# A change to a kernel

A Trainium2 kernel in raw Bass. Each change is traced through the code before it is run; then its result is given, and at the end why.

## The inputs

From the reference program:

~~~python
kernel_name = 'mk_sandwich_d1_jaxref_r8_1535c7'
~~~

The reference program's inputs, by name, type and shape:

~~~text
L0_attn_x: float32 [4, 512, 256]
L0_attn_q_project: float32 [2048, 256]
L0_attn_k_project: float32 [512, 256]
L0_attn_v_project: float32 [512, 256]
L0_attn_q_bias: float32 [2048]
L0_attn_k_bias: float32 [512]
L0_attn_v_bias: float32 [512]
L0_attn_o_project: float32 [256, 2048]
L0_attn_ln_weight: float32 [256]
L0_ffn_ln1_w: float32 [256]
L0_ffn_wq: float32 [256, 2048]
L0_ffn_wk: float32 [256, 512]
L0_ffn_wv: float32 [256, 512]
L0_ffn_wo: float32 [2048, 256]
L0_ffn_ln2_w: float32 [256]
L0_ffn_gate_w: float32 [256, 8]
L0_ffn_w1: float32 [8, 256, 1024]
L0_ffn_w2: float32 [8, 1024, 256]
L0_ffn_w3: float32 [8, 256, 1024]
~~~

## The kernel

This version passes the check below. Parts that the changes do not touch are left out, as marked.

~~~python
from contextlib import ExitStack
import concourse.bass as bass
from concourse import mybir
F32 = mybir.dt.float32
F32R = mybir.dt.float32r
BF16 = mybir.dt.bfloat16
I32 = mybir.dt.int32
U32 = mybir.dt.uint32
ALU = mybir.AluOpType
ACT = mybir.ActivationFunctionType
AX_X = mybir.AxisListType.X
P = 128
B, S, H = 4, 512, 256
T = B * S
TILES = T // P
KT = H // P
QT = S // P
G = 4
QROWS = 512
QTILES = QROWS // P
WROWS = QROWS + 2 * P
PROJ = WROWS // P
T_K, T_V = QTILES, QTILES + 1
STEPS = B * G
D1, D2 = 128, 64
E, F = 8, 1024
FT = F // P
TB = T // 512
LN_EPS = 1e-5
# ... lines 30 to 38 stand in the diff
            wb_in, ob_in, ln_in, gate_in, w1_in, w2_in, w3_in, out):
    with ExitStack() as ctx:
        def sb(name, shape, dt=F32, stack=ctx):
            return stack.enter_context(nc.sbuf_tensor(name, shape, dt))
        def sem(name):
            return ctx.enter_context(nc.semaphore(name))
        bank = [ctx.enter_context(nc.psum_tensor(f"bank{i}", [P, 512], F32)) for i in range(8)]
        score_bank, turn_bank, o_bank, x_bank = bank[0:4], bank[4:6], bank[6], bank[7]
# ... lines 47 to 52 stand in the diff
        causal = sb("causal", [P, P])
        identity_b = sb("identity_b", [P, P], BF16)
        causal_b = sb("causal_b", [P, P], BF16)
        iota_i = sb("iota_i", [P, TILES, E], I32)
# ... lines 57 to 62 stand in the diff
        root = sb("root", [P, TILES])
        inv1 = sb("inv1", [P, TILES])
        inv2 = sb("inv2", [P, TILES])
        scale = sb("scale", [P, TILES])
# ... lines 67 to 73 left out
        pick = sb("pick", [P, TILES, E])
        combine = sb("combine", [P, TILES, E])
# ... lines 76 to 95 stand in the diff
        negmax = sb("negmax", [P, N_PROB], stack=both)
# ... lines 97 to 104 stand in the diff
        w3_odd = sb("w3_odd", [P, KT, F])
        w2_odd = sb("w2_odd", [P, FT, H])
        gated = sb("gated", [P, N_GATED, S])
        rectified = sb("rectified", [P, 2, S])
# ... lines 109 to 113 left out
        acc_cleared = sem("acc_cleared")
# ... lines 115 to 127 left out
        down_done = sem("down_done")
        expert_added = sem("expert_added")
# ... lines 130 to 163 stand in the diff
            x_v = x_in.rearrange("(i p) h -> p i h", p=P)
            sp.dma_start(x[:, :, :], x_v).then_inc(x_loaded, 16)
            sp.dma_start(ln_w[:, :, :], ln_in).then_inc(tables_loaded, 16)
            sp.dma_start(bias[:, :, :], ba_in).then_inc(tables_loaded, 16)
            sp.dma_start(cosT[:, :], cos_in).then_inc(tables_loaded, 16)
# ... lines 169 to 176 stand in the diff
            def load_expert(e, par):
                sp.dma_start(w1_sb[par][:, :, :], w1_in[bass.ds(e * H, H), :]
                             .rearrange("(k p) n -> p k n", p=P)).then_inc(weights_loaded[par], 16)
                sp.dma_start(w3_sb[par][:, :, :], w3_in[bass.ds(e * H, H), :]
                             .rearrange("(k p) n -> p k n", p=P)).then_inc(weights_loaded[par], 16)
                sp.dma_start(w2_sb[par][:, :, :], w2_in[bass.ds(e * F, F), :]
                             .rearrange("(k p) n -> p k n", p=P)).then_inc(weights_loaded[par], 16)
            for ph in phases:
# ... lines 185 to 202 stand in the diff
                    sp.wait_ge(down_done, DOWN0 + FT * TB * (2 * pair + par + 1))
                    load_expert(2 * pair + par + 2, par)
            sp.wait_ge(out_ready, 1)
            sp.dma_start(out.rearrange("(i p) h -> p i h", p=P), x[:, :, :]).then_inc(stored, 16)
            sp.wait_ge(stored, 16)
        @block.gpsimd
        def _(pool):
            pool.memset(identity[:, :], 0.0).then_inc(acc_cleared, 1)
            pool.memset(causal[:, :], 0.0).then_inc(acc_cleared, 1)
            pool.wait_ge(acc_cleared, 2)
            pool.affine_select(out=identity[:, :], in_=identity[:, :], compare_op=ALU.not_equal, fill=1.0,
                               base=0, pattern=[[-1, P]], channel_multiplier=1).then_inc(consts_ready, 1)
            pool.affine_select(out=causal[:, :], in_=causal[:, :], compare_op=ALU.is_ge, fill=MASKED,
                               base=0, pattern=[[-1, P]], channel_multiplier=1).then_inc(consts_ready, 1)
# ... lines 217 to 237 stand in the diff
                for b in range(B):
                    pe.wait_ge(rows_ready, B * norm + b + 1)
                    for k in range(KT):
                        for i in range(QT):
                            mm = pe.transpose(bank[KT * b + k][:, i * P:(i + 1) * P],
                                              htok[:, QT * b + i, k * P:(k + 1) * P], identity[:, :])
                        mm.then_inc(rows_turned, 1)
# ... lines 245 to 266 stand in the diff
                    if u % ph.group == 0:
                        pe.wait_ge(c["q_ready"], QTILES * s + u // ph.group + 1)
                    if u == 0:
# ... lines 270 to 280 stand in the diff
                    q = u % QT
                    pe.wait_ge(c["norm_ready"], s * ph.units + u + 1)
                    pe.wait_ge(c["pt_ready"], s * ph.units + u + 1)
                    for k in range(q + 1):
# ... lines 285 to 345 stand in the diff
                turn_rows(ph.number)
                attention(ph)
            turn_rows(2)
            for i in range(TILES):
                for k in range(KT):
                    mm = pe.matmul(logit_bank[:, i * E:(i + 1) * E], hT[:, k, i * P:(i + 1) * P], gate_w[:, k, :],
                                   start=(k == 0), stop=(k == KT - 1))
            mm.then_inc(logits_ready, 1)
            pe.sem_inc(down_done, DOWN0)
            def expert_step(m, tb, par):
                def up(f):
                    pe.wait_ge(gated_ready, FT * m + f + 1)
                    for dst, w in ((up_bank[f % 2], w1_sb[par]), (lin_bank[f % 2], w3_sb[par])):
                        for k in range(KT):
                            mm = pe.matmul(dst[:, :], w[:, k, f * P:(f + 1) * P], hT[:, k, bass.ds(tb * 512, 512)],
                                           start=(k == 0), stop=(k == KT - 1))
                    mm.then_inc(up_ready, 1)
                def down(f):
                    if f == 0:
                        pe.wait_ge(expert_added, ADDED0 + m)
                    pe.wait_ge(gated_ready, GATED0 + FT * m + f + 1)
                    for q in range(QT):
                        mm = pe.matmul(down_bank[q // 2][:, (q % 2) * H:(q % 2 + 1) * H],
# ... lines 369 to 377 left out
            with pe.Fori(0, E // 2) as pair:
                for par in range(2):
                    with pe.Fori(0, TB) as tb:
                        pe.wait_ge(weights_loaded[par], 48 * (pair + 1))
                        expert_step((2 * pair + par) * TB + tb, tb, par)
        @block.scalar
        def _(act):
# ... lines 385 to 389 left out
            def take_rows(norm):
                if norm == 0:
                    act.wait_ge(tables_loaded, 5 * 16)
                for b in range(B):
                    for k in range(KT):
                        act.wait_ge(rows_turned, B * KT * norm + KT * b + k + 1)
                        act.activation(hT[:, k, b * S:(b + 1) * S], bank[KT * b + k][:, :], ACT.Copy,
                                       scale=ln_w[:, norm, k:k + 1]).then_inc(hT_ready, 1)
            def attention(ph):
# ... lines 399 to 442 stand in the diff
                    act.wait_ge(c["max_ready"], s * ph.units + u + 1)
                    act.wait_ge(c["pt_psum_ready"], s * ph.units + u + 1)
                    act.activation(probs[:, i, 0:w], score_bank[u % N_SCORE][:, 0:w], ACT.Exp,
                                   bias=negmax[:, i:i + 1], accum_out=rowsum[:, i:i + 1])\
                        .then_inc(c["probs_ready"], 1)
                def take_turned(s, u):
                    q = u % QT
                    j = u // ph.group
                    i = 0 if ph.first else u // QT % 2
                    act.wait_ge(c["pt_psum_ready"], PTPSUM0 + s * ph.units + u + 1)
                    if u % ph.group == 0:
                        act.wait_ge(c["o_psum_ready"], QTILES * s + j + 1)
# ... lines 455 to 475 stand in the diff
            attention(phases[0])
            for _ in range(3):
                root_of_square()
            take_rows(1)
            attention(phases[1])
# ... lines 481 to 492 left out
        def _(dve):
# ... lines 494 to 498 left out
            def moments(src):
                for i in range(TILES):
                    ins = dve.bn_stats(stats[:, i, :], src[:, i, :])
# ... lines 502 to 514 left out
            def scaled(dst, src, factor, sum_sem=None):
                for i in range(TILES):
                    ins = dve.tensor_scalar(dst[:, i, :], src[:, i, :], factor[:, i:i + 1], shift[:, i:i + 1],
                                            ALU.mult, ALU.add)
                    if sum_sem is not None and i % QT == QT - 1:
                        ins.then_inc(sum_sem, 1)
                if sum_sem is None:
                    link(ins)
            def times(dst, src, factor):
                for i in range(TILES):
                    ins = dve.tensor_scalar(dst[:, i, :], src[:, i, :], factor[:, i:i + 1], None, ALU.mult)
                    if i % QT == QT - 1:
                        ins.then_inc(rows_ready, 1)
            def norm_of_norm(eps):
                moments(x)
                inverse_root(inv1, var, LN_EPS)
                link(dve.tensor_tensor(scale[:, :], inv1[:, :], inv1[:, :], ALU.mult))
                link(dve.tensor_tensor(scale[:, :], scale[:, :], var, ALU.mult))
                inverse_root(inv2, scale[:, :], eps)
            def add_norm_of_acc():
# ... lines 535 to 537 left out
                scaled(acc, acc, inv1)
# ... lines 539 to 584 stand in the diff
                    dve.tensor_reduce(negmax[:, i:i + 1], score_bank[u % N_SCORE][:, 0:(u % QT + 1) * P], AX_X,
                                      ALU.max, negate=True).then_inc(c["max_ready"], 1)
                def normalise(s, u):
                    i = u % N_PROB
                    w = (u % QT + 1) * P
                    dve.wait_ge(c["probs_ready"], PROBS0 + s * ph.units + u + 1)
                    dve.reciprocal(rinv[:, i:i + 1], rowsum[:, i:i + 1]).then_inc(c["rinv_ready"], 1)
                    dve.wait_ge(c["rinv_ready"], s * ph.units + u + 1)
                    dve.tensor_scalar(probs[:, i, 0:w], probs[:, i, 0:w], rinv[:, i:i + 1], None, ALU.mult)\
# ... lines 594 to 626 stand in the diff
            minus_mean_times(scale)
            scaled(htok, x, scale, rows_ready)
            dve.wait_ge(acc_cleared, 3)
            attention(phases[0])
# ... lines 631 to 641 left out
            dve.sem_inc(gated_ready, GATED0)
            dve.sem_inc(expert_added, ADDED0)
# ... lines 644 to 712 left out
        "wa_in": np.concatenate([tiles("L0_attn_q_project", QROWS), tiles("L0_attn_k_project", P),
                                 tiles("L0_attn_v_project", P)], axis=2).reshape(G * H, WROWS),
# ... lines 715 to 735 left out
~~~

## The check

Each version is built for the chip and then run in the instruction-level simulator with its race detector on. The run must end, and the outputs must be finite and agree with the reference within bounds. A version can fail by a data race, a semaphore race, a deadlock, NaN or inf, wrong values, a read of memory that it has not written, or a refusal by the build. The simulator fills memory that was never written with NaN and refuses most reads of bytes that still belong to an earlier tile. The race detector takes semaphore waits and drains, with what follows from them, as order. Queue order serves between TensorE's matmuls and transposes, except in the row-tile case below; on another engine it does not order a compute instruction's write after an earlier compute instruction's read, whatever the distance. It also counts as data races, when nothing orders them, two engines on one PSUM bank and 32-partition quadrant, reads included; two matmuls from different row tiles of one tiling mode into one bank and quadrant; and two Pool instructions in which different Q7 cores both read or both write the same 16 partitions, the cores being counted from each operand's start partition. A wait on an engine's compute instruction covers its earlier compute instructions. Most reads of SBUF or PSUM bytes last written under another tensor's name are refused, padding included.

## Change 1, to the kernel above

~~~diff
--- before.py
+++ after.py
@@ -30,9 +30,10 @@
 RMS_A_EPS = 1e-6
 RMS_B_EPS = 1e-5
 MASKED = -1e30
-LAG = 3
+LAG = 4
+VALUES_LAG = 2
 N_SCORE = 4
-N_PROB = 4
+N_PROB = 8
 N_TURN = 2
 N_GATED = 4
 def program(nc, x_in, cos_in, sin_in, wa_in, ba_in, oa_in,
@@ -47,6 +48,10 @@
         up_bank, lin_bank, down_bank, logit_bank = bank[0:2], bank[2:4], bank[4:6], bank[6]
         x = sb("x", [P, TILES, H])
         acc = sb("acc", [P, TILES, H])
+        second_keys = ExitStack()
+        k_hi = sb("k_hi", [P, 2, 2, S], F32R, stack=second_keys)
+        k_lo = sb("k_lo", [P, 2, 2, S], F32R, stack=second_keys)
+        second_keys.close()
         htok = sb("htok", [P, TILES, H])
         hT = sb("hT", [P, KT, T])
         identity = sb("identity", [P, P])
@@ -57,6 +62,7 @@
         iota_e = sb("iota_e", [P, TILES, E])
         ln_w = sb("ln_w", [P, 3, KT])
         gate_w = sb("gate_w", [P, KT, E])
+        ones = sb("ones", [P, 1])
         stats = sb("stats", [P, TILES, 6])
         mv = sb("mv", [P, TILES, 2])
         square = sb("square", [P, TILES])
@@ -76,20 +82,20 @@
         both, first_only, second_only = ExitStack(), ExitStack(), ExitStack()
         cosT = sb("cosT", [P, S], stack=first_only)
         sinT = sb("sinT", [P, S], stack=first_only)
-        unroped = sb("unroped", [P, 2, S], stack=first_only)
         times_cos = sb("times_cos", [P, 2, S], stack=first_only)
         times_sin = sb("times_sin", [P, 2, S], stack=first_only)
         qT = sb("qT", [P, QTILES, S], stack=first_only)
+        kT = sb("kT", [P, 2, S], stack=first_only)
         first_only.close()
         w1_even = sb("w1_even", [P, KT, F])
         w3_even = sb("w3_even", [P, KT, F])
         w2_even = sb("w2_even", [P, FT, H])
         bias = sb("bias", [P, G, PROJ], stack=both)
-        w_qkv = sb("w_qkv", [P, KT, WROWS], stack=both)
+        w_qkv = sb("w_qkv", [P, 2, KT, WROWS], stack=both)
         w_o = sb("w_o", [P, QTILES, H], stack=both)
-        kT = sb("kT", [P, S], stack=both)
+        projected = sb("projected", [P, 2, S], stack=both)
         vT = sb("vT", [P, S], stack=both)
-        v = sb("v", [P, QT, P], stack=both)
+        v = sb("v", [P, 2, QT, P], stack=both)
         probs = sb("probs", [P, N_PROB, S], stack=both)
         probsT = sb("probsT", [P, 2, 2, QT, S], stack=both)
         oT = sb("oT", [P, QTILES, S], stack=both)
@@ -97,8 +103,6 @@
         rowsum = sb("rowsum", [P, N_PROB], stack=both)
         rinv = sb("rinv", [P, N_PROB], stack=both)
         q_hl = sb("q_hl", [P, 2 * QTILES, S], F32R, stack=second_only)
-        k_hi = sb("k_hi", [P, 2, S], F32R, stack=second_only)
-        k_lo = sb("k_lo", [P, 2, S], F32R, stack=second_only)
         second_only.close()
         both.close()
         w1_odd = sb("w1_odd", [P, KT, F])
@@ -130,34 +134,94 @@
         stored = sem("stored")
         out_ready = sem("out_ready")
         def attention_sems(tag):
-            names = ["w_loaded", "wo_loaded", "proj_psum_ready", "proj_evacuated", "cos_ready", "sin_ready",
-                     "q_ready", "k_ready", "q_high", "k_high", "v_psum_ready", "v_ready", "scores_ready",
-                     "max_ready", "probs_ready", "rinv_ready", "norm_ready", "pt_psum_ready", "pt_ready",
-                     "o_psum_ready", "oT_ready", "y_psum_ready", "y_added"]
+            names = ["w_loaded", "wo_loaded", "proj_psum_ready", "x_bank_empty", "cos_ready", "sin_ready",
+                     "high_ready", "q_ready", "k_ready", "v_psum_ready", "scores_ready", "max_ready", "probs_ready",
+                     "rinv_ready", "norm_ready", "pt_psum_ready", "pt_ready", "o_psum_ready", "o_bank_empty",
+                     "y_psum_ready"]
             return {n: sem(f"{n}_{tag}") for n in names}
         class Phase:
-            def __init__(self, number, head, w_dram, o_dram):
+            def __init__(self, number, head, w_dram, o_dram, slots):
                 self.number = number
                 self.first = number == 0
                 self.sems = attention_sems("ab"[number])
                 self.units = QROWS // head * QT
                 self.group = self.units // QTILES
                 self.w_dram, self.o_dram = w_dram, o_dram
-        phases = [Phase(0, D1, wa_in, oa_in), Phase(1, D2, wb_in, ob_in)]
+                self.slots = {u: list(ev) for u, ev in slots.items()}
+                for j in range(QTILES):
+                    u = (j + 1) * self.group - 1 + LAG + VALUES_LAG
+                    self.slots.setdefault(u % self.units, []).append(("values", j, -(u // self.units)))
+            def events(self, u, kind):
+                return [e for e in self.slots.get(u, []) if kinds[kind](e)]
+            def before(self, of, event, kind):
+                n = 0
+                for u in range(self.units):
+                    for e in self.slots.get(u, []):
+                        if e == event:
+                            return n
+                        n += kinds[kind](e) and e[2] in of
+                raise ValueError(event)
+            def per_step(self, of, kind):
+                return sum(kinds[kind](e) and e[2] in of for ev in self.slots.values() for e in ev)
+            def number_of(self, s, event, kind):
+                start = PROLOGUE[kind]
+                if isinstance(s, int) and s == 0:
+                    return start + self.before((0, 1), event, kind)
+                if isinstance(s, int) and s == STEPS - 1:
+                    of = (-1, 0)
+                elif isinstance(s, int) and s == STEPS:
+                    of = (-1,)
+                else:
+                    of = (-1, 0, 1)
+                full = self.per_step((-1, 0, 1), kind)
+                start += self.per_step((0, 1), kind)
+                if isinstance(s, int) and s == STEPS:
+                    return (start + full * (STEPS - 2) + self.per_step((-1, 0), kind)
+                            + self.before(of, event, kind))
+                return full * (s - 1) + start + self.before(of, event, kind)
+            def parity_of(self, s, parity, event):
+                return self.number_of(s if isinstance(s, int) else 2 - parity, event, "rotate") % 2
+            def two_before(self, s, event):
+                row = [e for u in sorted(self.slots) for e in self.events(u, "rotate")]
+                n = row.index(event)
+                _, t, d = row[n - 2]
+                d -= n < 2
+                return ("k_ready", s + d + 1) if t == T_K else ("q_ready", QTILES * (s + d) + t + 1)
+        kinds = {
+            "x": lambda e: e[0] in ("project", "output"),
+            "o": lambda e: e[0] in ("values", "turn_v"),
+            "project": lambda e: e[0] == "project",
+            "rotate": lambda e: e[0] == "project" and e[1] != T_V,
+        }
+        FIRST_TILES = (0, 1, 2, T_K, T_V)
+        PROLOGUE = {"x": 5, "o": 1, "project": 5, "rotate": 4}
+        phases = [
+            Phase(0, D1, wa_in, oa_in, {
+                0: [("project", 3, 0)], 2: [("project", T_K, 1)], 4: [("project", 0, 1)], 7: [("output", 0, -1)],
+                8: [("output", 1, -1)], 10: [("project", 1, 1)], 12: [("project", 2, 1)], 14: [("project", T_V, 1)],
+                15: [("turn_v", 0, 1)]}),
+            Phase(1, D2, wb_in, ob_in, {
+                0: [("project", 3, 0)], 2: [("project", T_K, 1)], 7: [("output", 0, -1)], 9: [("output", 1, -1)],
+                11: [("project", 0, 1)], 16: [("project", 1, 1)], 24: [("project", 2, 1)],
+                27: [("project", T_V, 1)], 31: [("turn_v", 0, 1)]}),
+        ]
         PROBS0, PTPSUM0, PT0, OPSUM0 = N_SCORE, N_PROB, N_TURN, 2
         GATED0, DOWN0 = 2, N_GATED
-        Y0, ADDED0 = 1, 1
-        def steps(eng, body):
-            with eng.Fori(0, STEPS - 1) as s:
-                body(s, False)
-            body(STEPS - 1, True)
-        def projection_slot(ph, u):
-            if u >= ph.units:
-                return 3 + u - ph.units
-            return u // ph.group if u % ph.group == ph.group - 1 and u // ph.group < 3 else None
-        def values_slot(ph, u):
-            n = u - LAG
-            return n // ph.group if n >= 0 and n % ph.group == ph.group - 1 else None
+        ADDED0 = 1
+        def steps(eng, slot, ph):
+            def step(s, parity, of, upto=ph.units):
+                for u in range(upto):
+                    slot(s, parity, u, of)
+            step(0, 0, (0, 1))
+            with eng.Fori(0, (STEPS - 2) // 2) as pair:
+                step(2 * pair + 1, 1, (-1, 0, 1))
+                step(2 * pair + 2, 0, (-1, 0, 1))
+            step(STEPS - 1, 1, (-1, 0))
+            step(STEPS, 0, (-1,), max(u for u, ev in ph.slots.items() if any(e[2] == -1 for e in ev)) + 1)
+        def unit_at(ph, s, u, back, of):
+            if u >= back:
+                return (s, u - back) if 0 in of else None
+            return (s - 1, ph.units + u - back) if -1 in of else None
         block = ctx.enter_context(nc.Block())
         @block.sync
         def _(sp):
@@ -169,8 +233,9 @@
             sp.dma_start(sinT[:, :], sin_in).then_inc(tables_loaded, 16)
             sp.dma_start(gate_w[:, :, :], gate_in.rearrange("(k p) e -> p k e", p=P)).then_inc(tables_loaded, 16)
             def load_w(ph, s):
-                sp.dma_start(w_qkv[:, :, :], ph.w_dram[bass.ds((s % G) * H, H), :]
-                             .rearrange("(k p) n -> p k n", p=P)).then_inc(ph.sems["w_loaded"], 16)
+                sp.dma_start(w_qkv[:, bass.ds(s % 2, 1), :, :].rearrange("p a k n -> p (a k) n"),
+                             ph.w_dram[bass.ds((s % G) * H, H), :].rearrange("(k p) n -> p k n", p=P))\
+                    .then_inc(ph.sems["w_loaded"], 16)
             def load_wo(ph, s):
                 sp.dma_start(w_o[:, :, :], ph.o_dram[bass.ds((s % G) * QROWS, QROWS), :]
                              .rearrange("(k p) n -> p k n", p=P)).then_inc(ph.sems["wo_loaded"], 16)
@@ -185,18 +250,21 @@
                 c = ph.sems
                 load_w(ph, 0)
                 load_wo(ph, 0)
+                load_w(ph, 1)
                 if not ph.first:
                     load_expert(0, 0)
-                sp.wait_ge(c["proj_psum_ready"], PROJ)
-                load_w(ph, 1)
-                with sp.Fori(0, STEPS - 2) as s:
-                    sp.wait_ge(c["proj_psum_ready"], PROJ * (s + 2))
+                last_tile = ("project", 3, 0)
+                sp.wait_ge(c["proj_psum_ready"], ph.number_of(0, last_tile, "project") + 1)
+                load_w(ph, 2)
+                with sp.Fori(1, STEPS - 2) as s:
+                    sp.wait_ge(c["proj_psum_ready"], ph.number_of(s, last_tile, "project") + 1)
                     load_w(ph, s + 2)
-                    sp.wait_ge(c["y_psum_ready"], 2 * (s + 1))
-                    load_wo(ph, s + 1)
-                sp.wait_ge(c["y_psum_ready"], 2 * (STEPS - 1))
-                load_wo(ph, STEPS - 1)
-                sp.wait_ge(c["y_added"], Y0 + 2 * STEPS)
+                    sp.wait_ge(c["y_psum_ready"], 2 * s)
+                    load_wo(ph, s)
+                for s in (STEPS - 2, STEPS - 1):
+                    sp.wait_ge(c["y_psum_ready"], 2 * s)
+                    load_wo(ph, s)
+                sp.wait_ge(c["x_bank_empty"], ph.number_of(STEPS, ("output", 1, -1), "x") + 1)
             load_expert(1, 1)
             with sp.Fori(0, E // 2 - 1) as pair:
                 for par in range(2):
@@ -217,21 +285,63 @@
             pool.iota(iota_i[:, :, :], pattern=[[0, TILES], [1, E]], base=0, channel_multiplier=0)\
                 .then_inc(consts_ready, 1)
             pool.memset(acc[:, :, :], 0.0).then_inc(acc_cleared, 1)
+            pool.memset(ones[:, :], 1.0).then_inc(acc_cleared, 1)
             pool.wait_ge(consts_ready, 3)
             pool.tensor_copy(identity_b[:, :], identity[:, :]).then_inc(small_ready, 1)
             pool.tensor_copy(causal_b[:, :], causal[:, :]).then_inc(small_ready, 1)
             pool.tensor_copy(iota_e[:, :, :], iota_i[:, :, :]).then_inc(small_ready, 1)
-            c = phases[0].sems
+            pool.wait_ge(acc_cleared, 4)
             pool.wait_ge(tables_loaded, 5 * 16)
-            def times_cosine(sp_, t):
-                pool.wait_ge(c["proj_evacuated"], PROJ * sp_ + t + 1)
-                pool.tensor_tensor(times_cos[:, t % 2, :], unroped[:, t % 2, :], cosT[:, :], ALU.mult)\
-                    .then_inc(c["cos_ready"], 1)
-            for t in range(T_K + 1):
-                times_cosine(0, t)
-            with pool.Fori(1, STEPS) as s:
-                for t in range(T_K + 1):
-                    times_cosine(s, t)
+            def attention(ph):
+                c = ph.sems
+                def take_projected(sp_, t, parity, i, x_number, number):
+                    pool.wait_ge(c["x_bank_empty"], x_number + 1)
+                    if ph.first:
+                        pool.tensor_tensor(times_cos[:, i, :], projected[:, i, :], cosT[:, :], ALU.mult)\
+                            .then_inc(c["cos_ready"], 1)
+                        return
+                    high_seen = number + 1
+                    if t < T_K:
+                        if not (isinstance(sp_, int) and sp_ == 0):
+                            pool.wait_ge(c["scores_ready"], (sp_ - 1) * ph.units + (t + 1) * ph.group)
+                        halves = (slice(0, D2), slice(D2, P))
+                        for n in range(2):
+                            part = projected[halves[n], i, :]
+                            ins = pool.tensor_tensor(q_hl[halves[n], 2 * t + n, :], part,
+                                                     ones[halves[n], 0:1].broadcast_to([D2, S]), ALU.mult)
+                        ins.then_inc(c["high_ready"], 1)
+                        pool.wait_ge(c["high_ready"], high_seen)
+                        for n in range(2):
+                            ins = pool.tensor_tensor(q_hl[halves[1 - n], 2 * t + n, :], projected[halves[n], i, :],
+                                                     q_hl[halves[n], 2 * t + n, :].bitcast(F32), ALU.subtract)
+                        ins.then_inc(c["q_ready"], 1)
+                        return
+                    buf = parity
+                    for kv in range(2):
+                        rows = slice(kv * D2, (kv + 1) * D2)
+                        for half in range(2):
+                            part = projected[rows, i, :]
+                            ins = pool.tensor_tensor(k_hi[half * D2:(half + 1) * D2, buf, kv, :], part,
+                                                     ones[rows, 0:1].broadcast_to([D2, S]), ALU.mult)
+                    ins.then_inc(c["high_ready"], 1)
+                    pool.wait_ge(c["high_ready"], high_seen)
+                    for kv in range(2):
+                        rows = slice(kv * D2, (kv + 1) * D2)
+                        for half in range(2):
+                            ins = pool.tensor_tensor(k_lo[half * D2:(half + 1) * D2, buf, kv, :],
+                                                     projected[rows, i, :], k_hi[rows, buf, kv, :].bitcast(F32),
+                                                     ALU.subtract)
+                    ins.then_inc(c["k_ready"], 1)
+                for n, t in enumerate(FIRST_TILES[:-1]):
+                    take_projected(0, t, 0, n % 2, n, n)
+                def slot(s, parity, u, of):
+                    for e in ph.events(u, "rotate"):
+                        if e[2] in of:
+                            take_projected(s + e[2], e[1], (parity + e[2]) % 2, ph.parity_of(s, parity, e),
+                                           ph.number_of(s, e, "x"), ph.number_of(s, e, "rotate"))
+                steps(pool, slot, ph)
+            attention(phases[0])
+            attention(phases[1])
         @block.tensor
         def _(pe):
             def turn_rows(norm):
@@ -245,22 +355,24 @@
                 pe.wait_ge(hT_ready, B * KT * (norm + 1))
             def attention(ph):
                 c = ph.sems
-                def project(sp_, t):
-                    if t == 0:
+                def project(sp_, t, parity, x_number):
+                    if x_number is not None:
+                        pe.wait_ge(c["x_bank_empty"], x_number)
+                    if t == T_K or (isinstance(sp_, int) and sp_ == 0):
                         pe.wait_ge(c["w_loaded"], 16 * (sp_ + 1))
-                    else:
-                        pe.wait_ge(c["proj_evacuated"], PROJ * sp_ + t)
                     b = sp_ // G
                     for k in range(KT):
-                        mm = pe.matmul(x_bank[:, :], w_qkv[:, k, t * P:(t + 1) * P],
+                        mm = pe.matmul(x_bank[:, :], w_qkv[:, parity, k, t * P:(t + 1) * P],
                                        hT[:, k, bass.ds(b * S, S)], start=(k == 0), stop=(k == KT - 1))
                     mm.then_inc(c["proj_psum_ready"], 1)
-                def turn_v(sp_):
-                    pe.wait_ge(c["proj_evacuated"], PROJ * (sp_ + 1))
+                def turn_v(x_number, o_number):
+                    pe.wait_ge(c["x_bank_empty"], x_number + 1)
+                    if o_number is not None:
+                        pe.wait_ge(c["o_bank_empty"], o_number)
                     for i in range(QT):
                         mm = pe.transpose(o_bank[:, i * P:(i + 1) * P], vT[:, i * P:(i + 1) * P], identity[:, :])
                     mm.then_inc(c["v_psum_ready"], 1)
-                def scores(s, u):
+                def scores(s, parity, u):
                     h, q = u // QT, u % QT
                     w = (q + 1) * P
                     dst = score_bank[u % N_SCORE]
@@ -270,11 +382,12 @@
                         pe.wait_ge(c["k_ready"], s + 1)
                     pe.wait_ge(c["probs_ready"], s * ph.units + u + 1)
                     if ph.first:
-                        pe.matmul(dst[:, 0:w], qT[:, h, q * P:w], kT[:, 0:w], start=True, stop=False)
+                        pe.matmul(dst[:, 0:w], qT[:, h, q * P:w], kT[:, parity, 0:w], start=True, stop=False)
                     else:
-                        kv = h // 4
-                        pe.matmul(dst[:, 0:w], q_hl[:, h, q * P:w], k_hi[:, kv, 0:w], start=True, stop=False)
-                        pe.matmul(dst[:, 0:w], q_hl[:, h, q * P:w], k_lo[:, kv, 0:w], start=False, stop=False)
+                        kv, wide = h // 4, max(w, 2 * P)
+                        for n, part in enumerate((k_hi, k_lo)):
+                            pe.matmul(dst[:, 0:wide], q_hl[:, h, q * P:w], part[:, parity, kv, 0:wide],
+                                      start=(n == 0), stop=False)
                     pe.matmul(dst[:, q * P:w], identity_b[:, :], causal_b[:, :], start=False, stop=True)\
                         .then_inc(c["scores_ready"], 1)
                 def turn(s, u):
@@ -285,61 +398,55 @@
                         mm = pe.transpose(turn_bank[u % N_TURN][:, k * P:(k + 1) * P],
                                           probs[:, u % N_PROB, k * P:(k + 1) * P], identity[:, :])
                     mm.then_inc(c["pt_psum_ready"], 1)
-                def values(s, j):
-                    if j == 0:
-                        pe.wait_ge(c["v_ready"], s + 1)
-                        pe.wait_ge(c["y_added"], Y0 + 2 * s)
-                    else:
-                        pe.wait_ge(c["oT_ready"], QTILES * s + j)
+                def values(s, parity, j, o_number):
+                    pe.wait_ge(c["o_bank_empty"], o_number)
                     pe.wait_ge(c["pt_ready"], PT0 + s * ph.units + (j + 1) * ph.group)
                     for k in range(QT):
                         if ph.first:
-                            mm = pe.matmul(o_bank[:, k * P:S], v[:, k, :], probsT[:, j % 2, 0, k, k * P:S],
+                            mm = pe.matmul(o_bank[:, k * P:S], v[:, parity, k, :], probsT[:, j % 2, 0, k, k * P:S],
                                            start=(k == 0), stop=(k == QT - 1))
                         else:
                             kv = j // 2
                             for i in range(2):
                                 mm = pe.matmul(o_bank[i * D2:(i + 1) * D2, k * P:S],
-                                               v[:, k, kv * D2:(kv + 1) * D2], probsT[:, j % 2, i, k, k * P:S],
-                                               start=(k == 0), stop=(k == QT - 1))
+                                               v[:, parity, k, kv * D2:(kv + 1) * D2],
+                                               probsT[:, j % 2, i, k, k * P:S], start=(k == 0), stop=(k == QT - 1))
                     mm.then_inc(c["o_psum_ready"], 1)
-                def output(s, i, dst):
+                def output(s, i, x_number, o_number):
+                    if i == 0:
+                        pe.wait_ge(c["wo_loaded"], 16 * (s + 1))
+                        pe.wait_ge(c["o_bank_empty"], o_number + 1)
+                    pe.wait_ge(c["x_bank_empty"], x_number)
                     for q in range(2 * i, 2 * i + 2):
                         for j in range(QTILES):
-                            mm = pe.matmul(dst[:, (q % 2) * H:(q % 2 + 1) * H], oT[:, j, q * P:(q + 1) * P],
+                            mm = pe.matmul(x_bank[:, (q % 2) * H:(q % 2 + 1) * H], oT[:, j, q * P:(q + 1) * P],
                                            w_o[:, j, :], start=(j == 0), stop=(j == QTILES - 1))
                     mm.then_inc(c["y_psum_ready"], 1)
                 pe.sem_inc(c["pt_psum_ready"], PTPSUM0)
                 pe.sem_inc(c["o_psum_ready"], OPSUM0)
-                for t in range(PROJ):
-                    project(0, t)
-                turn_v(0)
-                def body(s, last):
-                    for u in range(ph.units + LAG):
-                        if u < ph.units:
-                            scores(s, u)
-                        if u >= LAG:
-                            turn(s, u - LAG)
-                        t = projection_slot(ph, u)
-                        if t is not None and not last:
-                            if t == 0:
-                                pe.wait_ge(c["y_added"], Y0 + 2 * s)
-                            project(s + 1, t)
-                        j = values_slot(ph, u)
-                        if j is not None:
-                            values(s, j)
-                    pe.wait_ge(c["wo_loaded"], 16 * (s + 1))
-                    pe.wait_ge(c["oT_ready"], QTILES * (s + 1))
-                    if last:
-                        pe.wait_ge(c["y_added"], Y0 + 2 * s)
-                    else:
-                        pe.wait_ge(c["proj_evacuated"], PROJ * (s + 2))
-                    output(s, 0, x_bank)
-                    if not last:
-                        turn_v(s + 1)
-                        pe.wait_ge(c["v_ready"], s + 2)
-                    output(s, 1, o_bank)
-                steps(pe, body)
+                for n, t in enumerate(FIRST_TILES):
+                    project(0, t, 0, n if n else None)
+                turn_v(len(FIRST_TILES) - 1, None)
+                def slot(s, parity, u, of):
+                    if 0 in of and u < ph.units:
+                        scores(s, parity, u)
+                    back = unit_at(ph, s, u, LAG, of)
+                    if back:
+                        turn(*back)
+                    for e in ph.slots.get(u, []):
+                        kind, arg, d = e
+                        if d not in of:
+                            continue
+                        if kind == "project":
+                            project(s + d, arg, (parity + d) % 2, ph.number_of(s, e, "x"))
+                        elif kind == "turn_v":
+                            turn_v(ph.number_of(s, ("project", T_V, 1), "x"), ph.number_of(s, e, "o"))
+                        elif kind == "values":
+                            values(s + d, (parity + d) % 2, arg, ph.number_of(s, e, "o"))
+                        else:
+                            output(s + d, arg, ph.number_of(s, e, "x"),
+                                   ph.number_of(s, ("values", QTILES - 1, -1), "o"))
+                steps(pe, slot, ph)
             pe.wait_ge(consts_ready, 2)
             pe.wait_ge(small_ready, 2)
             for ph in phases:
@@ -399,44 +506,26 @@
                 c = ph.sems
                 act.sem_inc(c["probs_ready"], PROBS0)
                 act.sem_inc(c["pt_ready"], PT0)
-                def take_projection(sp_, t, is_first):
-                    act.wait_ge(c["proj_psum_ready"], PROJ * sp_ + t + 1)
+                def take_projection(sp_, t, i, number, before):
+                    act.wait_ge(c["proj_psum_ready"], number + 1)
                     if t == T_V:
-                        if not is_first:
-                            act.wait_ge(c["v_psum_ready"], sp_)
-                        if ph.first:
-                            act.activation(vT[:, :], x_bank[:, :], ACT.Identity,
-                                           bias=bias[:, bass.ds(sp_ % G, 1), t])\
-                                .then_inc(c["proj_evacuated"], 1)
-                        else:
-                            act.activation(vT[:, :], x_bank[:, :], ACT.Copy).then_inc(c["proj_evacuated"], 1)
-                        return
+                        dst = vT[:, :]
+                        before = ("v_psum_ready", sp_)
+                    else:
+                        dst = projected[:, i, :]
+                    if before[0] and not (isinstance(before[1], int) and before[1] == 0):
+                        act.wait_ge(c[before[0]], before[1])
                     if ph.first:
-                        if t >= 2:
-                            act.wait_ge(c["q_ready"], QTILES * sp_ + t - 1)
-                        elif not is_first:
-                            act.wait_ge(c["k_ready" if t == 0 else "q_ready"], (1 if t == 0 else QTILES) * sp_)
-                        act.activation(unroped[:, t % 2, :], x_bank[:, :], ACT.Identity,
-                                       bias=bias[:, bass.ds(sp_ % G, 1), t]).then_inc(c["proj_evacuated"], 1)
-                        return
-                    if t < T_K:
-                        if not is_first:
-                            act.wait_ge(c["scores_ready"], (sp_ - 1) * ph.units + (t + 1) * ph.group)
-                        act.activation(q_hl[0:D2, 2 * t, :], x_bank[0:D2, :], ACT.Copy, scale=D2 ** -0.5)
-                        act.activation(q_hl[D2:P, 2 * t + 1, :], x_bank[D2:P, :], ACT.Copy, scale=D2 ** -0.5)\
-                            .then_inc(c["q_high"], 1)
+                        ins = act.activation(dst, x_bank[:, :], ACT.Identity, bias=bias[:, bass.ds(sp_ % G, 1), t])
+                    elif t < T_K:
+                        ins = act.activation(dst, x_bank[:, :], ACT.Copy, scale=D2 ** -0.5)
                     else:
-                        if not is_first:
-                            act.wait_ge(c["scores_ready"], sp_ * ph.units)
-                        for kv in range(2):
-                            for half in range(2):
-                                ins = act.activation(k_hi[half * D2:(half + 1) * D2, kv, :],
-                                                     x_bank[kv * D2:(kv + 1) * D2, :], ACT.Copy)
-                        ins.then_inc(c["k_high"], 1)
-                def take_v(sp_):
+                        ins = act.activation(dst, x_bank[:, :], ACT.Copy)
+                    ins.then_inc(c["x_bank_empty"], 1)
+                def take_v(sp_, parity):
                     act.wait_ge(c["v_psum_ready"], sp_ + 1)
-                    act.activation(v[:, :, :], o_bank[:, :].rearrange("p (i d) -> p i d", i=QT), ACT.Copy)\
-                        .then_inc(c["v_ready"], 1)
+                    act.activation(v[:, parity, :, :], o_bank[:, :].rearrange("p (i d) -> p i d", i=QT), ACT.Copy)\
+                        .then_inc(c["o_bank_empty"], 1)
                 def exponentials(s, u):
                     w = (u % QT + 1) * P
                     i = u % N_PROB
@@ -455,21 +544,27 @@
                     act.activation(probsT[:, j % 2, i, 0:q + 1, q * P:(q + 1) * P],
                                    turn_bank[u % N_TURN][:, 0:(q + 1) * P].rearrange("p (k n) -> p k n", n=P),
                                    ACT.Copy).then_inc(c["pt_ready"], 1)
-                for t in range(PROJ):
-                    take_projection(0, t, True)
-                take_v(0)
-                def body(s, last):
-                    for u in range(ph.units + LAG):
-                        if u < ph.units:
-                            exponentials(s, u)
-                        if u >= LAG:
-                            take_turned(s, u - LAG)
-                        t = projection_slot(ph, u)
-                        if t is not None and not last:
-                            take_projection(s + 1, t, False)
-                    if not last:
-                        take_v(s + 1)
-                steps(act, body)
+                for n, t in enumerate(FIRST_TILES):
+                    take_projection(0, t, n % 2, n, ("q_ready", max(n - 1, 0)))
+                take_v(0, 0)
+                def slot(s, parity, u, of):
+                    if 0 in of and u < ph.units:
+                        exponentials(s, u)
+                    back = unit_at(ph, s, u, LAG, of)
+                    if back:
+                        take_turned(*back)
+                    for e in ph.slots.get(u, []):
+                        kind, arg, d = e
+                        if d not in of:
+                            continue
+                        if kind == "project" and arg == T_V:
+                            take_projection(s + d, arg, None, ph.number_of(s, e, "project"), None)
+                        elif kind == "project":
+                            take_projection(s + d, arg, ph.parity_of(s, parity, e), ph.number_of(s, e, "project"),
+                                            ph.two_before(s, e))
+                        elif kind == "turn_v":
+                            take_v(s + d, (parity + d) % 2)
+                steps(act, slot, ph)
             root_of_square()
             root_of_square()
             take_rows(0)
@@ -539,46 +634,20 @@
                 return dve.tensor_tensor(x[:, :, :], x[:, :, :], acc[:, :, :], ALU.add)
             def attention(ph):
                 c = ph.sems
-                def take_projection(sp_, t, is_first):
-                    if t == T_V:
-                        return
+                def rotate(sp_, t, parity, i, x_number, number):
                     queries = t < T_K
-                    def wait_unused():
-                        if not is_first:
-                            dve.wait_ge(c["scores_ready"], (sp_ - 1) * ph.units + (t + 1) * ph.group if queries
-                                        else sp_ * ph.units)
-                    if ph.first:
-                        i = t % 2
-                        dve.wait_ge(c["proj_evacuated"], PROJ * sp_ + t + 1)
-                        dve.tensor_tensor(times_sin[0:D1 // 2, i, :], unroped[D1 // 2:D1, i, :],
-                                          sinT[D1 // 2:D1, :], ALU.mult)
-                        dve.tensor_tensor(times_sin[D1 // 2:D1, i, :], unroped[0:D1 // 2, i, :],
-                                          sinT[0:D1 // 2, :], ALU.mult).then_inc(c["sin_ready"], 1)
-                        dve.wait_ge(c["sin_ready"], (T_K + 1) * sp_ + t + 1)
-                        dve.wait_ge(c["cos_ready"], (T_K + 1) * sp_ + t + 1)
-                        wait_unused()
-                        dst = qT[:, t, :] if queries else kT[:, :]
-                        dve.tensor_tensor(dst, times_cos[:, i, :], times_sin[:, i, :], ALU.add)\
-                            .then_inc(c["q_ready" if queries else "k_ready"], 1)
-                        return
-                    if queries:
-                        dve.wait_ge(c["q_high"], QTILES * sp_ + t + 1)
-                        dve.scalar_tensor_tensor(out=q_hl[D2:P, 2 * t, :], in0=x_bank[0:D2, :], scalar=D2 ** -0.5,
-                                                 in1=q_hl[0:D2, 2 * t, :].bitcast(F32),
-                                                 op0=ALU.mult, op1=ALU.subtract)
-                        dve.scalar_tensor_tensor(out=q_hl[0:D2, 2 * t + 1, :], in0=x_bank[D2:P, :],
-                                                 scalar=D2 ** -0.5, in1=q_hl[D2:P, 2 * t + 1, :].bitcast(F32),
-                                                 op0=ALU.mult, op1=ALU.subtract).then_inc(c["q_ready"], 1)
-                    else:
-                        dve.wait_ge(c["k_high"], sp_ + 1)
-                        for kv in range(2):
-                            part = slice(kv * D2, (kv + 1) * D2)
-                            for half in range(2):
-                                ins = dve.tensor_tensor(k_lo[half * D2:(half + 1) * D2, kv, :], x_bank[part, :],
-                                                        k_hi[part, kv, :].bitcast(F32), ALU.subtract)
-                        ins.then_inc(c["k_ready"], 1)
-                    dve.wait_ge(c["q_ready" if queries else "k_ready"], QTILES * sp_ + t + 1 if queries else sp_ + 1)
-                    dve.sem_inc(c["proj_evacuated"], 1)
+                    dve.wait_ge(c["x_bank_empty"], x_number + 1)
+                    dve.tensor_tensor(times_sin[0:D1 // 2, i, :], projected[D1 // 2:D1, i, :],
+                                      sinT[D1 // 2:D1, :], ALU.mult)
+                    dve.tensor_tensor(times_sin[D1 // 2:D1, i, :], projected[0:D1 // 2, i, :],
+                                      sinT[0:D1 // 2, :], ALU.mult).then_inc(c["sin_ready"], 1)
+                    dve.wait_ge(c["sin_ready"], number + 1)
+                    dve.wait_ge(c["cos_ready"], number + 1)
+                    if queries and not (isinstance(sp_, int) and sp_ == 0):
+                        dve.wait_ge(c["scores_ready"], (sp_ - 1) * ph.units + (t + 1) * ph.group)
+                    dst = qT[:, t, :] if queries else kT[:, parity, :]
+                    dve.tensor_tensor(dst, times_cos[:, i, :], times_sin[:, i, :], ALU.add)\
+                        .then_inc(c["q_ready" if queries else "k_ready"], 1)
                 def maximum(s, u):
                     i = u % N_PROB
                     dve.wait_ge(c["scores_ready"], s * ph.units + u + 1)
@@ -594,33 +663,40 @@
                         .then_inc(c["norm_ready"], 1)
                 def take_values(s, j):
                     dve.wait_ge(c["o_psum_ready"], OPSUM0 + QTILES * s + j + 1)
-                    dve.tensor_copy(oT[:, j, :], o_bank[:, :]).then_inc(c["oT_ready"], 1)
-                def add_output(s, i, src):
+                    if j == 0 and not (isinstance(s, int) and s == 0):
+                        dve.wait_ge(c["y_psum_ready"], 2 * s)
+                    dve.tensor_copy(oT[:, j, :], o_bank[:, :]).then_inc(c["o_bank_empty"], 1)
+                def add_output(s, i, x_number):
                     dve.wait_ge(c["y_psum_ready"], 2 * s + i + 1)
-                    dve.wait_ge(c["y_added"], Y0 + 2 * s)
+                    dve.wait_ge(c["x_bank_empty"], x_number)
                     b = s // G
                     dst = acc[:, bass.ds(b * QT + 2 * i, 2), :]
-                    dve.tensor_tensor(dst, dst, src[:, :].rearrange("p (i h) -> p i h", i=2), ALU.add)\
-                        .then_inc(c["y_added"], 1)
-                dve.sem_inc(c["y_added"], Y0)
-                for t in range(PROJ):
-                    take_projection(0, t, True)
-                def body(s, last):
-                    for u in range(ph.units + LAG):
-                        if u < ph.units:
-                            maximum(s, u)
-                        if 1 <= u <= ph.units:
-                            normalise(s, u - 1)
-                        t = projection_slot(ph, u)
-                        if t is not None and not last:
-                            take_projection(s + 1, t, False)
-                        j = values_slot(ph, u)
-                        if j is not None:
-                            take_values(s, j)
-                    add_output(s, 0, x_bank)
-                    add_output(s, 1, o_bank)
-                steps(dve, body)
-                dve.wait_ge(c["y_added"], Y0 + 2 * STEPS)
+                    dve.tensor_tensor(dst, dst, x_bank[:, :].rearrange("p (i h) -> p i h", i=2), ALU.add)\
+                        .then_inc(c["x_bank_empty"], 1)
+                if ph.first:
+                    for n, t in enumerate(FIRST_TILES[:-1]):
+                        rotate(0, t, 0, n % 2, n, n)
+                def slot(s, parity, u, of):
+                    if 0 in of and u < ph.units:
+                        maximum(s, u)
+                    back = unit_at(ph, s, u, 1, of)
+                    if back:
+                        normalise(*back)
+                    if ph.first and u >= 1:
+                        for e in ph.events(u - 1, "rotate"):
+                            if e[2] in of:
+                                rotate(s + e[2], e[1], (parity + e[2]) % 2, ph.parity_of(s, parity, e),
+                                       ph.number_of(s, e, "x"), ph.number_of(s, e, "rotate"))
+                    for e in ph.slots.get(u, []):
+                        kind, arg, d = e
+                        if d not in of:
+                            continue
+                        if kind == "values":
+                            take_values(s + d, arg)
+                        elif kind == "output":
+                            add_output(s + d, arg, ph.number_of(s, e, "x"))
+                steps(dve, slot, ph)
+                dve.wait_ge(c["x_bank_empty"], ph.number_of(STEPS, ("output", 1, -1), "x") + 1)
             dve.wait_ge(x_loaded, 16)
             norm_of_norm(RMS_A_EPS)
             link(dve.tensor_tensor(scale[:, :], inv1[:, :], inv2[:, :], ALU.mult))
~~~

### Trace

1. Diff, in order.
- `LAG` 4, `VALUES_LAG` 2, `N_PROB` 8.
- `k_hi`/`k_lo` become `[P,2,2,S]`, allocated and closed before `htok`.
- `ones` is added.
- `unroped` is replaced by `projected`. `kT`, `v` and `w_qkv` get two buffers.
- The semaphores `proj_evacuated`, `oT_ready`, `y_added` and `v_ready` give way to `x_bank_empty` and `o_bank_empty`.
- `Phase` gains an event table and counting functions, and `steps` is unrolled by two.
- SP: `load_w` picks buffer `s % 2` and runs two steps ahead.
- Pool: it now does the cosine product and the phase 1 high/low split.
- PE, ACT, DVE: events by slot, with all projections and outputs through `x_bank`.

2. Aliasing. `k_hi` and `k_lo` take 2·2·512·4 = 8192 bytes each, 16384 together. `htok` takes 16·256·4 = 16384, so the overlay is exact. Are the keys written while transposes still read `htok`? Pool writes keys after `x_bank_empty`, which follows a projection, which follows `pe.wait_ge(hT_ready, ...)`, which follows the transposes. DVE leaves attention only after the final `x_bank_empty`, which comes after all scores. Closed.

3. Space. The `both` set plus `q_hl` comes to about 98 KiB, against about 88 before, when `k_hi` and `k_lo` stood there too. The first-phase set is 2+2+4+4+8+4 = 24 KiB, equal to the even expert weights. With about 70 KiB of base, the total is near 192 KiB, below 208.

4. Event positions. Phase 0 has 16 units and group 4: values fall at slots 9, 13, 1(-1), 5(-1) and outputs at 7, 8. Phase 1 has 32 units and group 8: values at 13, 21, 29, 5(-1), outputs at 7, 9. The last values event precedes output 0 in both. `oT[0]` is rewritten at slot 9 or 13, after `dve.wait_ge(c["y_psum_ready"], 2 * s)`.

5. Counts. The rotate total is 4 in the prologue, then 5 a step. In step 0, ("project",3,0) is number 4. In step 1 it is 9, and in step 15 it is 4+5+5·14 = 79. Ten rotations pass in a loop trip of two steps, so `2 - parity` gives the right buffer. `number_of` handles steps 0, 15 and 16 separately, and the sums agree.

6. Is `projected` reused too early? In steady state `two_before` names number n-2. In step 0 the prologue order is 0, 1, 2, K, then 3. Tile 3 (number 4, buffer 0) follows tile 2 there, yet the wait is `q_ready` ≥ 2, which covers only tile 1. ACT first runs `exponentials(0, 0)`, which waits for `max_ready`. That maximum follows scores, which waited for `k_ready` ≥ 1. The K rotation comes after tile 2 on the same engine, DVE in phase 0 and Pool in phase 1. Closed by `pe.wait_ge(c["k_ready"], s + 1)`.

7. Key buffers. Pool's K branch has no `scores_ready` wait of its own before writing K of step s+1. The last readers are the scores of step s-1, issued on PE before that projection, and the chain `proj_psum_ready` → `x_bank_empty` carries the order. Queries wait explicitly for tile t's scores: projections at 11, 16, 24 follow units 7, 15, 23. No cycle.

8. Pool legality. All phase 1 operands are 64 partitions in SBUF starting at 0 or 64, so each 16-partition group always belongs to the same core. Low parts wait `high_ready`, counting 1, 2, 3 and onward, one per call. No PSUM operand remains on Pool.

9. Bank handover. `x_bank_empty` is raised by ACT (project) and DVE (output). Each PE use waits for the running number, so the increments are chained. `o_bank_empty` likewise. `v[parity]` is last read by values 3 at slot 5 and rewritten at slot 15 or 31.

10. Weight loads. Before, `load_w(ph, 1)` came after `sp.wait_ge(c["proj_psum_ready"], PROJ)`, so load 0 had been consumed. Now:
`load_w(ph, 0)`, `load_wo(ph, 0)`, `load_w(ph, 1)` are issued with nothing between. Both weight loads do `.then_inc(ph.sems["w_loaded"], 16)`. PE's first project does `pe.wait_ge(c["w_loaded"], 16 * (sp_ + 1))`, that is 16, then reads `w_qkv[:, 0, ...]`. Which load brings the 16? Either may: the Trainium skill's "DMA: Bandwidth & Descriptors" page says completion is not FIFO per issuing engine, and that two DMAs in flight on one semaphore can fill each other's count. Being issued from the same SP queue does not close this.

11. Does a later line cure it? In step 0, SP waits for project(0, 3) (slot 0) and issues `load_w(ph, 2)`. PE asks for 32 only at slot 2, in project(1, K). Load 1 and load 2 may therefore both be pending when 32 is tested, so loads 0 and 2 could meet it. A middle trip, s = 5: load 7 is issued after project(5, 3), while the wait for load 6 (112) comes at slot 2. The overlap recurs at every step. The last trip, s = 13, issues load 15 before PE's wait of 240 for load 14. The separate buffers protect against overwriting but do not identify the completed load.

12. Other shared counts. `tables_loaded` is waited at 80, the sum of all five. The expert weights use one semaphore per parity and the sum 48. `wo_loaded` has one load pending at a time, because `load_wo(s)` follows output of s-1. Only `w_loaded` is exposed.

13. Weighing. Buffer reuse, counts, banks and space close. The open point is `w_loaded`: a wait of 16 with two unordered increments of 16 pending, met at the first projection of phase 0 on every schedule. It would be reported as a wait that different increments can meet. The accompanying unordered read of `w_qkv` is the same fault as a data race, and ranks second. The forecast is a semaphore race.

Verdict before the run: it fails with a semaphore race (chance of passing: 12 in 100).

### Result

The version failed with a semaphore race.

~~~text
SemaphoreRace: PE (I-602) waits for semaphore $123 w_loaded_a >= 16, which can be met by SP (I-58) (incremented it to 16) and also by SP (I-60) (incremented it to 32): on hardware the wait may pass after either.
~~~

## Trying a fix

Step 10 of the trace found this fault. I-602 is PE's wait on `w_loaded_a` for 16; I-58 and I-60, both of SP, are `load_w(ph, 0)` and `load_w(ph, 1)`. Step 11 shows the overlap recurring each step, so each weight buffer needs its own count, with a static parity.

~~~diff
--- before.py
+++ after.py
@@ -135,5 +135,5 @@
         out_ready = sem("out_ready")
         def attention_sems(tag):
-            names = ["w_loaded", "wo_loaded", "proj_psum_ready", "x_bank_empty", "cos_ready", "sin_ready",
+            names = ["w_loaded0", "w_loaded1", "wo_loaded", "proj_psum_ready", "x_bank_empty", "cos_ready", "sin_ready",
                      "high_ready", "q_ready", "k_ready", "v_psum_ready", "scores_ready", "max_ready", "probs_ready",
                      "rinv_ready", "norm_ready", "pt_psum_ready", "pt_ready", "o_psum_ready", "o_bank_empty",
@@ -233,8 +233,8 @@
             sp.dma_start(sinT[:, :], sin_in).then_inc(tables_loaded, 16)
             sp.dma_start(gate_w[:, :, :], gate_in.rearrange("(k p) e -> p k e", p=P)).then_inc(tables_loaded, 16)
-            def load_w(ph, s):
-                sp.dma_start(w_qkv[:, bass.ds(s % 2, 1), :, :].rearrange("p a k n -> p (a k) n"),
+            def load_w(ph, s, parity):
+                sp.dma_start(w_qkv[:, parity, :, :],
                              ph.w_dram[bass.ds((s % G) * H, H), :].rearrange("(k p) n -> p k n", p=P))\
-                    .then_inc(ph.sems["w_loaded"], 16)
+                    .then_inc(ph.sems[f"w_loaded{parity}"], 16)
             def load_wo(ph, s):
                 sp.dma_start(w_o[:, :, :], ph.o_dram[bass.ds((s % G) * QROWS, QROWS), :]
@@ -249,17 +249,21 @@
             for ph in phases:
                 c = ph.sems
-                load_w(ph, 0)
+                load_w(ph, 0, 0)
                 load_wo(ph, 0)
-                load_w(ph, 1)
+                load_w(ph, 1, 1)
                 if not ph.first:
                     load_expert(0, 0)
                 last_tile = ("project", 3, 0)
                 sp.wait_ge(c["proj_psum_ready"], ph.number_of(0, last_tile, "project") + 1)
-                load_w(ph, 2)
-                with sp.Fori(1, STEPS - 2) as s:
+                load_w(ph, 2, 0)
+                def refill(s, parity):
                     sp.wait_ge(c["proj_psum_ready"], ph.number_of(s, last_tile, "project") + 1)
-                    load_w(ph, s + 2)
+                    load_w(ph, s + 2, parity)
                     sp.wait_ge(c["y_psum_ready"], 2 * s)
                     load_wo(ph, s)
+                with sp.Fori(0, (STEPS - 4) // 2) as pair:
+                    refill(2 * pair + 1, 1)
+                    refill(2 * pair + 2, 0)
+                refill(STEPS - 3, 1)
                 for s in (STEPS - 2, STEPS - 1):
                     sp.wait_ge(c["y_psum_ready"], 2 * s)
@@ -360,5 +364,5 @@
                         pe.wait_ge(c["x_bank_empty"], x_number)
                     if t == T_K or (isinstance(sp_, int) and sp_ == 0):
-                        pe.wait_ge(c["w_loaded"], 16 * (sp_ + 1))
+                        pe.wait_ge(c[f"w_loaded{parity}"], 8 * (sp_ + 2 - parity))
                     b = sp_ // G
                     for k in range(KT):
~~~

Loads s and s+2 share a semaphore, but the second is issued only after `project(s, 3)`, which follows PE's wait for the first. Counts are 16, 32 up to 128 on each. The SP loop covers s = 1 to 12 in six pairs, and 13 follows alone, so loads 3 to 15 are kept. One more semaphore per phase is cheap. The main risk is a fault hidden so far, above all in the values of Pool's F32R split, which this run never reached. Chance of passing: 77 in 100.

The patched version passed the check.

The check confirms the split counts together; no hunk was tested alone, and the patched version was not run on a chip. It cures the fault: each of PE's `w_loaded` waits now has one load that can meet it. SP still loads two steps ahead, so no overlap is given up, at the price of one more semaphore per phase. The cause's "recurring each step" holds for steps 0 to 13 only: in step 14 no load follows load 15.

## Why change 1 failed

The rule is in the message: a wait must not be one that different increments can meet. In the kernel before the change, `sp.wait_ge(c["proj_psum_ready"], PROJ)` stood before `load_w(ph, 1)`, so load 0 had been consumed first.

A chip would be exposed too. The Trainium skill's "DMA: Bandwidth & Descriptors" page says that in-flight DMAs sharing a semaphore can fill each other's count, with stale data observed on trn2. This kernel on a chip: not run.

The trace in hindsight. The forecast was right, and step 10 decided it. Step 11 recounts correctly: load 6 is awaited at 112 while load 7 may be pending, and load 14 at 240 while load 15 may be pending. Its "at every step" holds for steps 0 to 13 only: at step 14 PE waits for load 15 and no later load exists. Step 1 is wrong where it lists the cosine product as new on Pool: `times_cosine` ran there before the change, and only the phase 1 high/low split moved to it. The failing result settles only the first wait. The later overlaps of step 11 follow from the code, and the failing run did not reach a report on them. The patched version keeps the key overlay, event numbering and bank handover of steps 2 to 9, so those closures also held in the simulator. The unordered read of `w_qkv`, ranked second in step 13, is the same fault, and the patched version passes without a report of it.

To carry over. When a change adds a second buffer and issues its DMA load earlier, check for each wait whether a load that it does not count can raise the same semaphore before it passes. Such a load is safe when it is ordered after the wait, or after the completion of the loads that the wait counts; it races when it is ordered after neither. Separate destination buffers and one issuing queue do not tell the waiter which load has landed.
